# A change to a kernel

A Trainium2 kernel in raw Bass. Each change is traced through the code before it is run; then its result is given, and at the end why.

## The inputs

The reference program's inputs, by name, type and shape:

~~~text
L0_attn_emb: float32 [8, 256, 128]
L0_attn_W1: float32 [128, 128]
L0_attn_W2: float32 [128, 128]
L0_attn_W3: float32 [128, 128]
L0_attn_Wo: float32 [128, 128]
L0_ffn_Wqkv: float32 [6, 128, 3072]
L0_ffn_q_scale: float32 [6, 64]
L0_ffn_k_scale: float32 [6, 64]
L0_ffn_Wo: float32 [6, 1024, 128]
L0_ffn_ln_g: float32 [6, 128]
L0_ffn_ln_b: float32 [6, 128]
L0_ffn_W1: float32 [6, 128, 682]
L0_ffn_b1: float32 [6, 682]
L0_ffn_W2: float32 [6, 341, 128]
L0_ffn_b2: float32 [6, 128]
L0_c: float32 [8, 128]
L0_wmod: float32 [128, 768]
~~~

## The kernel

This version passes the check below. Parts that the changes do not touch are left out, as marked.

~~~python
from contextlib import ExitStack
import concourse.bass as bass
from concourse import mybir
ACT = mybir.ActivationFunctionType
ALU = mybir.AluOpType
AX = mybir.AxisListType
F32 = mybir.dt.float32
BF16 = mybir.dt.bfloat16
P = 128
B, N, E = 8, 256, 128
T = B * N
DEPTH = 6
AH, AD = 8, 16
AG = E // AD
AT = N // AH
H, D = 16, 64
INNER = H * D
W = 32
SPAN = 96
# ... lines 20 to 22 left out
ON = 66
OW = 96
HID = 341
HT = [(0, 128), (128, 128), (256, HID - 256)]
CH = 512
NC = T // CH
HP = N + 1
NEG = -1e30
CREDIT = 4
C_ID, C_MEAN, C_SUM2, C_MASK, C_ROPE, C_ROPE1 = 0, 128, 256, 384, 384 + 2 * SPAN, 384 + 2 * SPAN + 2 * 4 * D
C_END = C_ROPE1 + AG * AT
L_G, L_B, L_B2, L_BA, L_BG, L_END = 0, 1, 2, 3, 6, 9
def build(nc, xT, w1s, w2s, w3T, woT, cT, wmod, wqkv, scales, wo, params, w1, w2, consts, out):
    with ExitStack() as ctx:
        def sb(name, shape, dt=F32):
            return ctx.enter_context(nc.sbuf_tensor(name, shape, dt))
        def sem(name):
            return ctx.enter_context(nc.semaphore(name))
        cst = sb("cst", [P, C_END])
        ident = cst[:, C_ID:C_ID + P]
        mean_w = cst[:, C_MEAN:C_MEAN + P]
# ... lines 44 to 46 left out
        x1 = sb("x1", [P, T])
        h0 = sb("h0", [P, B * HP])
        h1 = sb("h1", [P, B * HP])
        mod = sb("mod", [P, 6, B])
        gate = sb("gate", [P, 2, B])
        wqkv_sb = sb("wqkv_sb", [P, 3 * INNER])
        wo_sb = sb("wo_sb", [P, INNER // P, E])
        w1_sb = sb("w1_sb", [P, 2 * HID])
        w2_sb = sb("w2_sb", [P, 3, E])
        par = sb("par", [P, L_END])
        scl = sb("scl", [P, 4, D])
        rope = sb("rope", [P, U, 4, D])
        k_t = sb("k_t", [P, U, H // 2, 2, SPAN])
        v_sb = sb("v_sb", [P, U, 2, H * VD + OW - VD])
        x_u = sb("x_u", [P, U, P])
        norm2 = sb("norm2", [P, 2 * H])
        norml = sb("norml", [P, 2 * H])
# ... lines 64 to 69 stand in the diff
            for s in shape:
                n *= s
            assert at + n <= 15 * 1024
            v = arena[:, at:at + n]
            if len(shape) == 2:
                v = v.rearrange("p (a b) -> p a b", a=shape[0])
            elif len(shape) == 3:
                v = v.rearrange("p (a b c) -> p a b c", a=shape[0], b=shape[1])
            return v
        t_cos = take(0, 2, INNER)
        t_sin = take(2048, 2, INNER)
        sq = take(4096, 2, INNER)
        q_t = take(6144, H // 2, P)
        s_sb = take(7168, 2, HC, SPAN)
# ... lines 84 to 96 stand in the diff
        a_raw = take(10240, 2, CH)
        a_w1 = take(11264, AG, 2 * AD)
        a_w2 = take(11520, AG, 2 * AD)
        a_w3 = take(11776, E)
        a_wo = take(11904, E)
        a_cT = take(12032, B)
        a_sil = take(12040, B)
        a_wm = take(12288, 6 * E)
        a_qs = sb("a_qs", [P, 2, P])
# ... lines 106 to 112 left out
        a_nmax = sb("a_nmax", [P, 8])
        a_den = sb("a_den", [P, 8])
        a_rden = sb("a_rden", [P, 8])
        ps = ctx.enter_context(nc.psum_tensor("ps", [P, 8, 512], F32))
        def pair_of_banks(g):
            return ps[:, 2 * g:2 * g + 2, :]
        names = """
        const_loaded x_loaded a_loaded mod_loaded w_a_loaded w_f_loaded w_q_loaded zeroed bf_ready
        silu_e silu_1 silu_r silu_ready mod_mm mod_ready gate_abs gate_sign
# ... lines 122 to 131 stand in the diff
        def ln_tensor(pe, src, ready, k):
            for c in range(NC):
                ready(pe, c)
# ... lines 135 to 170 stand in the diff
            sp.dma_start(cst[:, :], consts).then_inc(s["const_loaded"], 16)
            sp.dma_start(x1[:, :], xT).then_inc(s["x_loaded"], 16)
            sp.dma_start(a_cT, cT).then_inc(s["mod_loaded"], 16)
            sp.dma_start(a_wm, wmod).then_inc(s["mod_loaded"], 16)
            sp.dma_start(a_w1, w1s).then_inc(s["a_loaded"], 16)
            sp.dma_start(a_w2, w2s).then_inc(s["a_loaded"], 16)
            sp.dma_start(a_w3, w3T).then_inc(s["a_loaded"], 16)
            sp.dma_start(a_wo, woT).then_inc(s["a_loaded"], 16)
            sp.wait_ge(s["a_turned"], CREDIT + 32)
            with sp.Fori(0, DEPTH) as layer:
                sp.wait_ge(s["v_proj"], CREDIT + 16 * layer)
                sp.dma_start(wqkv_sb[:, :], wqkv[layer, :, :]).then_inc(s["w_q_loaded"], 16)
                sp.wait_ge(s["rope_ready"], CREDIT + layer)
                sp.dma_start(scl[:, :, :], scales[layer, :, :].unsqueeze(0).to_broadcast([P, 4, D]))\
                  .then_inc(s["w_q_loaded"], 16)
                sp.wait_ge(s["projected"], CREDIT + 16 * layer)
                sp.dma_start(wo_sb[:, :, :], wo[layer, :, :].rearrange("(c p) e -> p c e", p=P))\
                  .then_inc(s["w_a_loaded"], 16)
                sp.wait_ge(s["f_done"], CREDIT + NC * layer)
                sp.dma_start(w1_sb[:, :], w1[layer, :, :]).then_inc(s["w_f_loaded"], 16)
                sp.dma_start(w2_sb[:, 0:2, :], w2[layer, 0:256, :].rearrange("(c p) e -> p c e", p=P))\
# ... lines 192 to 200 stand in the diff
            pool.memset(v_sb[:, :, :, :], 1.0).then_inc(s["zeroed"], 1)
            pool.memset(k_t[:, :, :, :, :], 0.0).then_inc(s["zeroed"], 1)
            with pool.Fori(0, 2) as bb:
                with pool.Fori(0, AH) as head:
                    i = pool.snap(bb * AH + head)
                    col = pool.snap(bb * N + head * AT)
                    pool.wait_ge(s["a_scored"], CREDIT + 2 * i)
                    pool.wait_ge(s["a_k_ready"], AG)
                    for c in range(2):
                        pool.tensor_copy(a_qs[:, c, :].rearrange("p (g t) -> p g t", g=AG),
                                         a_q[:, :, bass.ds(col + 16 * c, 16)]).then_inc(s["a_staged"], 1)
                    pool.tensor_copy(a_ks[:, :].rearrange("p (g t) -> p g t", g=AG),
                                     a_k[:, :, bass.ds(col, AT)]).then_inc(s["a_staged"], 1)
# ... lines 214 to 217 left out
            pool.wait_ge(s["h0_ready"], B)
            def rotate(pair, m):
                n = 2 * pair + m
                for j in range(2):
                    pool.wait_ge(s["roped"], CREDIT + 4 * n + 2 * j + 2)
                    pool.tensor_tensor(t_cos[:, j, :], t_cos[:, j, :], t_sin[:, j, :], ALU.add)\
                        .then_inc(s["rope_added"], 1)
                pool.wait_ge(s["inverted"], CREDIT + n + 1)
                pool.wait_ge(s["rope_added"], CREDIT + 2 * n + 2)
# ... lines 227 to 247 stand in the diff
            pe.wait_ge(s["silu_ready"], 1)
            for k in range(6):
                mm = pe.matmul(ps[:, 7, B * k:B * k + B], a_wm[:, E * k:E * k + E], a_sil, start=True, stop=True)
            mm.then_inc(s["mod_mm"], 1)
            pe.wait_ge(s["mod_ready"], 1)
            pe.wait_ge(s["const_loaded"], 16)
# ... lines 254 to 256 left out
            pe.wait_ge(s["ln_scaled"], B)
            pe.wait_ge(s["a_loaded"], 64)
            for n, w in enumerate((a_w1, a_w2)):
                for g in range(AG):
# ... lines 261 to 263 left out
                    for j in range(4):
                        mm = pe.matmul(ps[32 * j:32 * j + 32, i % 4, :], w[:, g, :],
# ... lines 266 to 275 left out
            with pe.Fori(0, 2 * AH) as i:
                pe.wait_ge(s["a_staged"], 7 * i + 7)
                pe.wait_ge(s["a_v_ready"], CREDIT + 4 * i)
                for j in range(4):
                    mm = pe.matmul(ps[:, 6, P * j:P * j + P], a_hs[:, j, :, :].rearrange("p r t -> p (r t)"),
                                   a_w3, start=True, stop=True)
                mm.then_inc(s["a_v_mm"], 1)
                for half in range(2):
                    pe.wait_ge(s["a_exped"], CREDIT + 8 * i)
                    for q in range(4):
                        j, c = 2 * half + q // 2, q % 2
                        mm = pe.matmul(ps[:, 2 * half + q // 2, N * c:N * c + N],
# ... lines 288 to 290 left out
                for half in range(2):
                    pe.wait_ge(s["a_exped"], CREDIT + 8 * i + 4 * half + 4)
                    pe.wait_ge(s["a_pt_ready"], CREDIT + 2 * i + half)
                    for q in range(4):
                        for kh in range(2):
                            mm = pe.transpose(ps[:, 4 + q // 2, P * (2 * (q % 2) + kh):][:, 0:P],
# ... lines 297 to 317 left out
            def q_k(pair, m):
                n = 2 * pair + m
                pe.wait_ge(s["x_staged"], CREDIT + 2 * n + 2)
                for j, done in ((0, "q_proj"), (1, "k_proj")):
                    if j == 0:
                        pe.wait_ge(s["q_copied"], CREDIT + n)
                    else:
                        pe.wait_ge(s["k_copied"], CREDIT + 5 * pair + 3 * m)
                    for c in range(2):
                        mm = pe.matmul(ps[:, 2 * j + c, :], x_u[:, m, :],
                                       wqkv_sb[:, INNER * j + 512 * c:][:, 0:512], start=True, stop=True)
                    mm.then_inc(s[done], 1)
            def v(pair, m):
                n = 2 * pair + m
                pe.wait_ge(s["roped"], CREDIT + 4 * n + 2)
                pe.wait_ge(s["squared"], CREDIT + 2 * n + 2)
                for c in range(2):
                    mm = pe.matmul(ps[:, c, :], x_u[:, m, :], wqkv_sb[:, 2 * INNER + 512 * c:][:, 0:512],
                                   start=True, stop=True)
                mm.then_inc(s["v_proj"], 1)
# ... lines 338 to 350 left out
            def scores(pair, m):
# ... lines 352 to 354 left out
                for g in range(2):
# ... lines 356 to 359 left out
                    for c in range(2):
# ... lines 361 to 363 left out
                        for hh in range(4):
                            h = HC * g + 2 * hh + c
                            r = D * c
                            for j in range(2):
                                mm = pe.matmul(ps[64 * j:64 * j + 64, 4 + 2 * g + c, SPAN * hh:SPAN * hh + SPAN],
# ... lines 369 to 373 left out
            def turn_p(pair, m):
                n = 2 * pair + m
                for g in range(2):
                    pe.wait_ge(s["exped"], CREDIT + 2 * n + g + 1)
                    pe.wait_ge(s["centred"], CREDIT + 2 * n + g + 1)
                    for hh in range(HC):
                        mm = pe.transpose(ps[0:SPAN, 4 + 2 * g + hh // 4, P * (hh % 4):][:, 0:P],
                                          s_sb[:, g, hh, :], ident)
                    mm.then_inc(s["p_turned"], 1)
            def attend(pair, m):
                n = 2 * pair + m
                pe.wait_ge(s["v_copied"], CREDIT + 7 * pair + 3 + 4 * m)
                for g in range(2):
                    pe.wait_ge(s["p_copied"], CREDIT + 2 * n + g + 1)
                    for hh in range(HC):
                        h = HC * g + hh
                        for j in range(2):
                            mm = pe.matmul(ps[64 * j:64 * j + 64, 4 + 2 * g + hh // 4, OW * (hh % 4):][:, 0:ON],
# ... lines 392 to 395 left out
            def project(pair, m):
                n = 2 * pair + m
                pe.wait_ge(s["o_normed"], CREDIT + 2 * n + 2)
                for c in range(H // 2):
                    mm = pe.transpose(ps[:, 4 + c // 4, P * (c % 4):][:, 0:P], o_n[:, P * c:P * c + P], ident)
                mm.then_inc(s["o_turned"], 1)
            def project_out(pair, m):
                n = 2 * pair + m
                pe.wait_ge(s["o_copied"], CREDIT + n + 1)
                for c in range(H // 2):
                    mm = pe.matmul(ps[:, 6, 0:P], wo_sb[:, c, :], o_t[:, c, :], start=(c == 0),
                                   stop=(c == H // 2 - 1))
                mm.then_inc(s["projected"], 1)
            def step(pair, m, after):
                scores(pair, m)
                if after:
                    q_k(*after)
                turn_p(pair, m)
                if after:
                    v(*after)
                attend(pair, m)
                project(pair, m)
# ... lines 418 to 466 stand in the diff
            act.wait_ge(s["mod_loaded"], 32)
            act.activation(a_sil, a_cT, ACT.Exp, scale=-1.0).then_inc(s["silu_e"], 1)
            act.wait_ge(s["mod_mm"], 1)
            act.activation(mod[:, :, :].rearrange("p k b -> p (k b)"), ps[:, 7, 0:6 * B], ACT.Copy)\
               .then_inc(s["mod_ready"], 1)
            ln_scalar(act, 0)
            for g in range(AG):
                act.wait_ge(s["a_summed"], g + 1)
                act.activation(a_k[:, g, :], ps[:, 4 + g % 2, :], ACT.Copy).then_inc(s["a_k_ready"], 1)
            with act.Fori(0, 2 * AH) as i:
                act.wait_ge(s["a_v_mm"], i + 1)
                act.wait_ge(s["a_pv"], CREDIT + i)
# ... lines 479 to 483 left out
                for half in range(2):
                    act.wait_ge(s["a_negated"], 2 * i + half + 1)
                    act.wait_ge(s["a_turned"], CREDIT + 2 * i)
                    for q in range(4):
                        k = 4 * half + q
                        act.activation(a_p[:, k, :], ps[:, 2 * half + q // 2, N * (q % 2):][:, 0:N], ACT.Exp,
                                       bias=a_nmax[:, k:k + 1], scale=AH ** -0.5,
# ... lines 491 to 498 left out
            def squares(pair, m):
                n = 2 * pair + m
                act.wait_ge(s["k_proj"], CREDIT + n + 1)
                act.wait_ge(s["normed"], CREDIT + n)
                act.activation(sq[:, 1, :], pair_of_banks(1).rearrange("p a b -> p (a b)"),
                               ACT.Square).then_inc(s["squared"], 1)
                act.wait_ge(s["roped"], CREDIT + 4 * n + 2)
                act.activation(sq[:, 0, :], pair_of_banks(0).rearrange("p a b -> p (a b)"),
                               ACT.Square).then_inc(s["squared"], 1)
# ... lines 508 to 516 left out
            def copy_q_k(pair, m):
# ... lines 518 to 524 left out
                src = pair_of_banks(1).rearrange("p a (b c) -> p (a b) c", b=4)
# ... lines 526 to 531 left out
            def copy_v(pair, m):
# ... lines 533 to 546 left out
            def exps(pair, m):
                n = 2 * pair + m
                for g in range(2):
                    act.wait_ge(s["centred"], CREDIT + 2 * n + g + 1)
                    v = s_sb[:, g, :, :].rearrange("p h k -> p (h k)")
                    act.activation(v, v, ACT.Exp).then_inc(s["exped"], 1)
            def copy_p(pair, m):
                n = 2 * pair + m
                for g in range(2):
                    act.wait_ge(s["p_turned"], CREDIT + 2 * n + g + 1)
                    act.wait_ge(s["attended"], CREDIT + 2 * n)
                    act.activation(p_t[0:SPAN, HC * g:HC * g + HC, :].rearrange("p a b -> p (a b)"),
                                   pair_of_banks(2 + g)[0:SPAN].rearrange("p a b -> p (a b)"), ACT.Copy)\
                       .then_inc(s["p_copied"], 1)
            def copy_o(pair, m):
                n = 2 * pair + m
                act.wait_ge(s["o_turned"], CREDIT + n + 1)
                act.wait_ge(s["projected"], CREDIT + n)
                act.activation(o_t.rearrange("p a b -> p (a b)"),
                               pair_of_banks(2).rearrange("p a b -> p (a b)"), ACT.Copy)\
                   .then_inc(s["o_copied"], 1)
            def step(pair, m, after):
                exps(pair, m)
                if after:
                    squares(*after)
                copy_p(pair, m)
                if after:
                    copy_v(*after)
# ... lines 575 to 608 stand in the diff
                dve.sem_inc(s[name], CREDIT)
            dve.wait_ge(s["silu_e"], 1)
            dve.tensor_scalar(a_sil, a_sil, 1.0, None, ALU.add).then_inc(s["silu_1"], 1)
            dve.wait_ge(s["silu_1"], 1)
            dve.reciprocal(a_sil, a_sil).then_inc(s["silu_r"], 1)
            dve.wait_ge(s["silu_r"], 1)
            dve.tensor_tensor(a_sil, a_sil, a_cT, ALU.mult).then_inc(s["silu_ready"], 1)
            dve.wait_ge(s["const_loaded"], 16)
            dve.tensor_copy(ident_bf[:, :], ident).then_inc(s["bf_ready"], 1)
            dve.tensor_copy(mask_bf[:, :, :, :],
                            cst[:, C_MASK:C_MASK + U * SPAN].rearrange("p (m k) -> p m k", m=U)
                            .unsqueeze(2).to_broadcast([P, U, 4, SPAN])).then_inc(s["bf_ready"], 1)
# ... lines 621 to 629 left out
            dve.wait_ge(s["gate_abs"], 4)
            for n, k in enumerate((2, 5)):
                dve.scalar_tensor_tensor(gate[:, n, :], mod[:, k, :], -1.0, gate[:, n, :], ALU.add, ALU.mult)\
                   .then_inc(s["gate_sign"], 1)
            for k in (1, 4):
                dve.tensor_scalar(mod[:, k, :], mod[:, k, :], 1.0, None, ALU.add).then_inc(s["gate_sign"], 1)
# ... lines 636 to 642 stand in the diff
                                  mod[:, 0, b:b + 1], ALU.mult, ALU.add).then_inc(s["ln_scaled"], 1)
            dve.wait_ge(s["ln_scaled"], B)
            tab = cst[:, C_ROPE1:C_ROPE1 + AG * AT].rearrange("p (g t) -> p g t", g=AG)
            for n, dst in enumerate((a_q, a_k)):
                for g in range(AG):
                    i = n * AG + g
# ... lines 649 to 685 left out
                dve.sem_inc(s["ln_scaled"], 1)
# ... lines 687 to 690 left out
            def rope_products(pair, m):
# ... lines 692 to 706 left out
            def norms(pair, m):
                n = 2 * pair + m
                dve.wait_ge(s["squared"], CREDIT + 2 * n + 2)
                dve.wait_ge(s["logged"], CREDIT + n)
                dve.tensor_reduce(norm2[:, :], sq.rearrange("p a (h d) -> p (a h) d", h=H), AX.X, ALU.add)\
                   .then_inc(s["normed"], 1)
                dve.wait_ge(s["normed"], CREDIT + n + 1)
                dve.tensor_scalar(norm2[:, :], norm2[:, :], 1e-24, None, ALU.max).then_inc(s["guarded"], 1)
# ... lines 715 to 725 left out
            def normalise(pair, m, g):
# ... lines 727 to 737 left out
            def residual(pair, b, m):
                n = 2 * pair + m
                col = b * HP + (1 + P * m)
                dve.wait_ge(s["projected"], CREDIT + n + 1)
                dve.tensor_tensor(h1[:, bass.ds(col, P)], ps[:, 6, 0:P], h0[:, bass.ds(col, P)], ALU.add)\
                   .then_inc(s["att_done"], 1)
            def stage(b, m):
                col = b * HP + P * m
                dve.tensor_scalar(x_u[0:64, m, :], h0[0:64, bass.ds(col + 1, P)], 1.0, None, ALU.mult)\
                   .then_inc(s["x_staged"], 1)
                dve.tensor_scalar(x_u[64:128, m, :], h0[64:128, bass.ds(col, P)], 1.0, None, ALU.mult)\
                   .then_inc(s["x_staged"], 1)
            def scale_q(pair, m):
                n = 2 * pair + m
                dve.wait_ge(s["inverted"], CREDIT + n + 1)
                dve.wait_ge(s["rope_added"], CREDIT + 2 * n + 1)
                q = t_cos[:, 0, :].rearrange("p (h d) -> p h d", h=H)
                dve.tensor_tensor(q, q, rnorm[:, 0:H].unsqueeze(2).to_broadcast([P, H, D]), ALU.mult)\
                   .then_inc(s["q_scaled"], 1)
            def step(pair, b, m, after, ahead=None):
                centre(pair, m, 0)
                centre(pair, m, 1)
                if after:
                    rope_products(*after)
                    norms(*after)
                if ahead:
                    dve.wait_ge(s["v_proj"], CREDIT + 2 * pair + m + 1)
                    stage(b + 1, m)
                normalise(pair, m, 0)
                normalise(pair, m, 1)
# ... lines 768 to 820 stand in the diff
    c = np.zeros((P, C_END), f)
    c[:, C_ID:C_ID + P] = np.eye(P, dtype=f)
    c[:, C_MEAN:C_MEAN + P] = f(1 / 128)
    i = np.arange(P)
    c[:, C_SUM2:C_SUM2 + P] = (i[:, None] // 32 == i[None] // 32) & (i[:, None] % 16 == i[None] % 16)
    own = np.arange(SPAN)
# ... lines 827 to 836 left out
    scale = (base[None] ** power[:, None]).astype(f)
    cos, sin = np.cos(freqs), np.sin(freqs)
    for m in range(U):
        r = slice(P * m, P * m + P)
        for k, (a, x) in enumerate(((8 * cos * scale, 1), (8 * sin * scale, -1), (cos / scale, 1), (sin / scale, -1))):
            at = C_ROPE + D * (4 * m + k)
# ... lines 843 to 887 left out
~~~

## The check

Each version is built for the chip and then run in the instruction-level simulator with its race detector on. The run must end, and the outputs must be finite and agree with the reference within bounds. A version can fail by a data race, a semaphore race, a deadlock, NaN or inf, wrong values, a read of memory that it has not written, or a refusal by the build. The simulator fills memory that was never written with NaN and refuses most reads of bytes that still belong to an earlier tile.

## Change 1, to the kernel above

~~~diff
--- before.py
+++ after.py
@@ -64,6 +64,9 @@
         rnorm = sb("rnorm", [P, 2 * H])
         rmax = sb("rmax", [P, H])
         rden = sb("rden", [P, H])
+        f_x = sb("f_x", [P, 2, CH])
+        f_sq = sb("f_sq", [P, 2, CH])
+        f_xn = sb("f_xn", [P, NC, CH])
         arena = sb("arena", [P, 15 * 1024])
         def take(at, *shape):
             n = 1
@@ -84,13 +87,11 @@
         p_t = take(8704, H, P)
         o_n = take(11264, INNER)
         o_t = take(12288, H // 2, P)
-        f_x = take(0, NC, CH)
-        f_xc = take(2048, NC, CH)
-        f_sq = take(4096, NC, CH)
-        f_r = take(6144, NC, CH)
-        f_xn = take(8192, NC, CH)
-        f_g = take(10240, 3, CH)
-        f_a = take(11776, 3, CH)
+        f_g = take(7168, 3, CH)
+        f_a = take(8704, 3, CH)
+        ln_xc = take(2048, NC, CH)
+        ln_sq = take(4096, NC, CH)
+        ln_r = take(6144, NC, CH)
         a_h = take(0, T)
         a_q = take(2048, AG, T // 4)
         a_k = take(6144, AG, T // 4)
@@ -122,10 +123,11 @@
         ln_mean ln_centred ln_squared ln_var ln_log ln_rstd ln_normed ln_scaled
         a_proj a_roped a_summed a_k_ready a_staged a_v_mm a_v_ready a_scored a_maxed a_negated a_exped
         a_turned a_pt_ready a_pv a_recip a_o_ready a_out_mm x1_ready h0_ready
-        f_shifted f_up f_gated f_prod f_down f_done
+        f_shifted f_mean f_centred f_squared f_var f_log f_rstd f_normed f_scaled
+        f_gate_up f_value_up f_gated f_prod f_down f_done
         rope_ready x_staged q_proj k_proj v_proj squared roped normed guarded logged inverted
-        rope_added q_scaled k_scaled q_turned k_turned q_copied k_copied v_copied v_prev_loaded
-        scored maxed centred exped p_turned pp_turned p_copied pp_copied attended recip o_normed
+        rope_added q_scaled k_scaled q_turned k_turned q_copied k_copied v_copied
+        scored maxed centred exped p_turned p_copied attended recip o_normed
         o_turned o_copied projected att_done final_done stored
         """.split()
         s = {n: sem(n) for n in names}
@@ -135,36 +137,40 @@
                 pe.matmul(ps[:, c, :], mean_w, src[:, c, :], start=True, stop=True).then_inc(s["ln_mean"], 1)
             for c in range(NC):
                 pe.wait_ge(s["ln_squared"], NC * k + c + 1)
-                pe.matmul(ps[:, 4 + c, :], mean_w, f_sq[:, c, :], start=True, stop=True).then_inc(s["ln_var"], 1)
+                pe.matmul(ps[:, 4 + c, :], mean_w, ln_sq[:, c, :], start=True, stop=True).then_inc(s["ln_var"], 1)
         def ln_vector(dve, src, k):
             for c in range(NC):
                 dve.wait_ge(s["ln_mean"], NC * k + c + 1)
-                dve.tensor_tensor(f_xc[:, c, :], src[:, c, :], ps[:, c, :], ALU.subtract)\
+                dve.tensor_tensor(ln_xc[:, c, :], src[:, c, :], ps[:, c, :], ALU.subtract)\
                    .then_inc(s["ln_centred"], 1)
             for c in range(NC):
                 dve.wait_ge(s["ln_rstd"], NC * k + c + 1)
                 dve.wait_ge(s["ln_centred"], NC * k + c + 1)
-                dve.tensor_tensor(f_xc[:, c, :], f_xc[:, c, :], f_r[:, c, :], ALU.mult)\
+                dve.tensor_tensor(ln_xc[:, c, :], ln_xc[:, c, :], ln_r[:, c, :], ALU.mult)\
                    .then_inc(s["ln_normed"], 1)
         def ln_scalar(act, k):
             for c in range(NC):
                 act.wait_ge(s["ln_centred"], NC * k + c + 1)
-                act.activation(f_sq[:, c, :], f_xc[:, c, :], ACT.Square).then_inc(s["ln_squared"], 1)
+                act.activation(ln_sq[:, c, :], ln_xc[:, c, :], ACT.Square).then_inc(s["ln_squared"], 1)
             for c in range(NC):
                 act.wait_ge(s["ln_var"], NC * k + c + 1)
-                act.activation(f_r[:, c, :], ps[:, 4 + c, :], ACT.Ln, bias=1e-5).then_inc(s["ln_log"], 1)
+                act.activation(ln_r[:, c, :], ps[:, 4 + c, :], ACT.Ln, bias=1e-5).then_inc(s["ln_log"], 1)
                 act.wait_ge(s["ln_log"], NC * k + c + 1)
-                act.activation(f_r[:, c, :], f_r[:, c, :], ACT.Exp, scale=-0.5).then_inc(s["ln_rstd"], 1)
+                act.activation(ln_r[:, c, :], ln_r[:, c, :], ACT.Exp, scale=-0.5).then_inc(s["ln_rstd"], 1)
         x1_c = x1[:, :].rearrange("p (c t) -> p c t", c=NC)
         credited = """
-        f_shifted f_up f_gated f_prod f_down f_done rope_ready x_staged q_proj k_proj v_proj squared
-        roped normed guarded logged inverted rope_added q_scaled k_scaled q_turned k_turned q_copied
-        k_copied v_copied v_prev_loaded scored maxed centred exped p_turned pp_turned p_copied pp_copied
-        attended recip o_normed o_turned o_copied projected att_done a_scored a_exped a_v_ready
-        a_pt_ready a_o_ready a_pv a_turned
+        f_shifted f_mean f_centred f_squared f_var f_log f_rstd f_normed f_scaled
+        f_gate_up f_value_up f_gated f_prod f_down f_done
+        rope_ready x_staged q_proj k_proj v_proj squared roped normed guarded logged inverted
+        rope_added q_scaled k_scaled q_turned k_turned q_copied k_copied v_copied
+        scored maxed centred exped p_turned p_copied attended recip o_normed
+        o_turned o_copied projected att_done
+        a_scored a_exped a_v_ready a_pt_ready a_o_ready a_pv a_turned
         """.split()
         h0_b = h0[:, :].rearrange("p (b t) -> p b t", b=B)
         h1_b = h1[:, :].rearrange("p (b t) -> p b t", b=B)
+        def snap(engine, value):
+            return value if isinstance(value, int) else engine.snap(value)
         block = ctx.enter_context(nc.Block())
         @block.sync
         def _(sp):
@@ -192,9 +198,10 @@
                   .then_inc(s["w_f_loaded"], 16)
                 sp.dma_start(w2_sb[0:HT[2][1], 2, :], w2[layer, 256:HID, :]).then_inc(s["w_f_loaded"], 16)
                 sp.dma_start(par[:, :], params[layer, :, :]).then_inc(s["w_f_loaded"], 16)
-            sp.wait_ge(s["final_done"], B)
-            sp.dma_start(out, x1[:, :]).then_inc(s["stored"], 16)
-            sp.wait_ge(s["stored"], 16)
+            for c in range(NC):
+                sp.wait_ge(s["final_done"], 2 * c + 2)
+                sp.dma_start(out[:, CH * c:CH * c + CH], x1[:, CH * c:CH * c + CH]).then_inc(s["stored"], 16)
+            sp.wait_ge(s["stored"], 16 * NC)
         @block.gpsimd
         def _(pool):
             pool.memset(h0[:, :], 0.0).then_inc(s["zeroed"], 1)
@@ -227,21 +234,29 @@
                 k = t_cos[:, 1, :].rearrange("p (h d) -> p h d", h=H)
                 pool.tensor_tensor(k, k, rnorm[:, H:2 * H].unsqueeze(2).to_broadcast([P, H, D]), ALU.mult)\
                     .then_inc(s["k_scaled"], 1)
-            with pool.Fori(0, DEPTH) as layer:
-                first = pool.snap(layer * B)
+            def tables(layer):
                 pool.wait_ge(s["w_q_loaded"], 32 * layer + 32)
-                pool.wait_ge(s["f_done"], CREDIT + NC * layer)
+                pool.wait_ge(s["rope_added"], CREDIT + 32 * layer)
                 for m in range(U):
                     pool.tensor_tensor(rope[:, m, :, :],
                                        cst[:, C_ROPE + 4 * D * m:C_ROPE + 4 * D * (m + 1)]
                                        .rearrange("p (k d) -> p k d", k=4), scl[:, :, :], ALU.mult)
                 pool.drain().then_inc(s["rope_ready"], 1)
-                rotate(first, 0)
+            def layer_body(layer, more):
+                first = snap(pool, layer * B)
                 with pool.Fori(0, B - 1) as b:
                     pair = pool.snap(first + b)
                     rotate(pair, 1)
                     rotate(pair + 1, 0)
                 rotate(first + (B - 1), 1)
+                if more:
+                    tables(layer + 1)
+                    rotate(first + B, 0)
+            tables(0)
+            rotate(0, 0)
+            with pool.Fori(0, DEPTH - 1) as layer:
+                layer_body(layer, True)
+            layer_body(DEPTH - 1, False)
         @block.tensor
         def _(pe):
             pe.wait_ge(s["mod_loaded"], 32)
@@ -418,49 +433,102 @@
                 if after:
                     turn_q_k(*after)
                 project_out(pair, m)
-            pe.wait_ge(s["zeroed"], 3)
-            pe.wait_ge(s["bf_ready"], 2)
-            pe.wait_ge(s["h0_ready"], B)
-            with pe.Fori(0, DEPTH) as layer:
-                first = pe.snap(layer * B)
-                pe.wait_ge(s["w_q_loaded"], 32 * layer + 32)
-                pe.wait_ge(s["w_a_loaded"], 16 * layer + 16)
-                pe.wait_ge(s["f_done"], CREDIT + NC * layer)
-                q_k(first, 0)
-                v(first, 0)
-                turn_q_k(first, 0)
+            def mean(layer, c):
+                q = NC * layer + c
+                pe.wait_ge(s["f_shifted"], CREDIT + 2 * q + 2)
+                pe.wait_ge(s["f_centred"], CREDIT + q - 1)
+                pe.matmul(ps[:, c % 2, :], mean_w, f_x[:, c % 2, :], start=True, stop=True)\
+                  .then_inc(s["f_mean"], 1)
+            def variance(layer, c):
+                q = NC * layer + c
+                pe.wait_ge(s["f_squared"], CREDIT + q + 1)
+                pe.wait_ge(s["f_log"], CREDIT + q - 1)
+                pe.matmul(ps[:, 2 + c % 2, :], mean_w, f_sq[:, c % 2, :], start=True, stop=True)\
+                  .then_inc(s["f_var"], 1)
+            def last_step(layer, pair):
+                scores(pair, 1)
+                mean(layer, 0)
+                mean(layer, 1)
+                turn_p(pair, 1)
+                variance(layer, 0)
+                variance(layer, 1)
+                attend(pair, 1)
+                mean(layer, 2)
+                project(pair, 1)
+                variance(layer, 2)
+                project_out(pair, 1)
+            def feed_forward(layer, more):
+                first = NC * layer
+                def gate_up(c, i):
+                    at, size = HT[i]
+                    k = 3 * c + i
+                    pe.wait_ge(s["f_gated"], CREDIT + 3 * first + k - 1)
+                    pe.matmul(ps[0:size, 4 + k % 2, :], w1_sb[:, HID + at:HID + at + size], f_xn[:, c, :],
+                              start=True, stop=True).then_inc(s["f_gate_up"], 1)
+                def value_up(c, i):
+                    at, size = HT[i]
+                    pe.wait_ge(s["f_prod"], CREDIT + 3 * first + 3 * c + i)
+                    pe.matmul(ps[0:size, 6, :], w1_sb[:, at:at + size], f_xn[:, c, :],
+                              start=True, stop=True).then_inc(s["f_value_up"], 1)
+                def down(c, i):
+                    at, size = HT[i]
+                    pe.wait_ge(s["f_prod"], CREDIT + 3 * first + 3 * c + i + 1)
+                    if i == 0:
+                        pe.wait_ge(s["f_done"], CREDIT + first + c)
+                    mm = pe.matmul(ps[:, 7, :], w2_sb[0:size, i, :], f_a[0:size, i, :],
+                                   start=(i == 0), stop=(i == 2))
+                    if i == 2:
+                        mm.then_inc(s["f_down"], 1)
+                pe.wait_ge(s["w_f_loaded"], 64 * layer + 64)
+                for c in range(NC):
+                    if c == 3 and more:
+                        pe.wait_ge(s["w_q_loaded"], 32 * layer + 64)
+                        pe.wait_ge(s["w_a_loaded"], 16 * layer + 32)
+                        pe.wait_ge(s["f_centred"], CREDIT + first + NC)
+                        pe.wait_ge(s["f_log"], CREDIT + first + NC)
+                        q_k(layer * B + B, 0)
+                    pe.wait_ge(s["f_scaled"], CREDIT + first + c + 1)
+                    gate_up(c, 0)
+                    if c:
+                        down(c - 1, 2)
+                    else:
+                        pe.wait_ge(s["att_done"], CREDIT + 16 * layer + 16)
+                    value_up(c, 0)
+                    gate_up(c, 1)
+                    value_up(c, 1)
+                    down(c, 0)
+                    gate_up(c, 2)
+                    value_up(c, 2)
+                    down(c, 1)
+                    if c == 0:
+                        mean(layer, 3)
+                    if c == 1:
+                        variance(layer, 3)
+                down(NC - 1, 2)
+                if more:
+                    v(layer * B + B, 0)
+                    turn_q_k(layer * B + B, 0)
+            def layer_body(layer, more):
+                first = snap(pe, layer * B)
                 with pe.Fori(0, B - 1) as b:
                     pair = pe.snap(first + b)
                     step(pair, 0, (pair, 1))
                     step(pair, 1, (pair + 1, 0))
-                last = pe.snap(first + (B - 1))
+                last = snap(pe, first + (B - 1))
                 step(last, 0, (last, 1))
-                step(last, 1, None)
-                pe.wait_ge(s["w_f_loaded"], 64 * layer + 64)
-                pe.wait_ge(s["att_done"], CREDIT + 16 * layer + 16)
-                def shifted(pe, c):
-                    pe.wait_ge(s["f_shifted"], CREDIT + 2 * NC * layer + 2 * NC)
-                ln_tensor(pe, f_x, shifted, layer + 2)
-                for c in range(NC):
-                    n = NC * layer + c
-                    pe.wait_ge(s["ln_scaled"], n + 1 + B + B)
-                    if c == 0:
-                        pe.wait_ge(s["ln_rstd"], NC * layer + 3 * NC)
-                    if c:
-                        pe.wait_ge(s["f_gated"], CREDIT + 3 * n)
-                        pe.wait_ge(s["f_prod"], CREDIT + 3 * n)
-                    for k in range(2):
-                        for i, (at, size) in enumerate(HT):
-                            col = HID * (1 - k) + at
-                            pe.matmul(ps[0:size, 3 * (1 - k) + i, :], w1_sb[:, col:col + size], f_xn[:, c, :],
-                                      start=True, stop=True).then_inc(s["f_up"], 1)
-                    if c >= 2:
-                        pe.wait_ge(s["f_done"], CREDIT + n - 1)
-                    for i, (at, size) in enumerate(HT):
-                        pe.wait_ge(s["f_prod"], CREDIT + 3 * n + i + 1)
-                        mm = pe.matmul(ps[:, 6 + c % 2, :], w2_sb[0:size, i, :], f_a[0:size, i, :],
-                                       start=(i == 0), stop=(i == 2))
-                    mm.then_inc(s["f_down"], 1)
+                last_step(layer, last)
+                feed_forward(layer, more)
+            pe.wait_ge(s["zeroed"], 3)
+            pe.wait_ge(s["bf_ready"], 2)
+            pe.wait_ge(s["h0_ready"], B)
+            pe.wait_ge(s["w_q_loaded"], 32)
+            pe.wait_ge(s["w_a_loaded"], 16)
+            q_k(0, 0)
+            v(0, 0)
+            turn_q_k(0, 0)
+            with pe.Fori(0, DEPTH - 1) as layer:
+                layer_body(layer, True)
+            layer_body(DEPTH - 1, False)
         @block.scalar
         def _(act):
             act.preload_act_table_set("natural_log_exp_and_others")
@@ -575,34 +643,76 @@
                 copy_o(pair, m)
                 if after:
                     copy_q_k(*after)
-            act.wait_ge(s["zeroed"], 3)
-            with act.Fori(0, DEPTH) as layer:
-                act.preload_act_table_set("natural_log_exp_and_others")
-                first = act.snap(layer * B)
-                act.wait_ge(s["f_done"], CREDIT + NC * layer)
-                squares(first, 0)
-                copy_v(first, 0)
-                copy_q_k(first, 0)
+            def shift(layer, c):
+                act.wait_ge(s["att_done"], CREDIT + 16 * layer + 4 * c + 4)
+                act.wait_ge(s["f_centred"], CREDIT + NC * layer + c - 1)
+                act.activation(f_x[64:128, c % 2, :].rearrange("p (b t) -> p b t", b=2),
+                               h1_b[64:128, 2 * c:2 * c + 2, 0:N], ACT.Copy).then_inc(s["f_shifted"], 1)
+            def square(layer, c):
+                q = NC * layer + c
+                act.wait_ge(s["f_centred"], CREDIT + q + 1)
+                act.wait_ge(s["f_normed"], CREDIT + q - 1)
+                act.activation(f_sq[:, c % 2, :], f_xn[:, c, :], ACT.Square).then_inc(s["f_squared"], 1)
+            def inverse_deviation(layer, c):
+                q = NC * layer + c
+                act.wait_ge(s["f_var"], CREDIT + q + 1)
+                act.activation(f_sq[:, c % 2, :], ps[:, 2 + c % 2, :], ACT.Ln, bias=1e-5).then_inc(s["f_log"], 1)
+                act.wait_ge(s["f_log"], CREDIT + q + 1)
+                act.activation(f_sq[:, c % 2, :], f_sq[:, c % 2, :], ACT.Exp, scale=-0.5)\
+                   .then_inc(s["f_rstd"], 1)
+            def last_step(layer, pair):
+                shift(layer, 0)
+                shift(layer, 1)
+                exps(pair, 1)
+                square(layer, 0)
+                square(layer, 1)
+                copy_p(pair, 1)
+                shift(layer, 2)
+                inverse_deviation(layer, 0)
+                inverse_deviation(layer, 1)
+                copy_o(pair, 1)
+                square(layer, 2)
+                inverse_deviation(layer, 2)
+                shift(layer, 3)
+            def gates(layer, c):
+                for i, (at, size) in enumerate(HT):
+                    k = 3 * c + i
+                    act.wait_ge(s["f_gate_up"], CREDIT + 3 * NC * layer + k + 1)
+                    act.wait_ge(s["f_prod"], CREDIT + 3 * NC * layer + k - 2)
+                    act.activation(f_g[0:size, i, :], ps[0:size, 4 + k % 2, :], ACT.Gelu,
+                                   bias=par[0:size, L_BG + i:L_BG + i + 1]).then_inc(s["f_gated"], 1)
+            def feed_forward(layer, more):
+                act.wait_ge(s["attended"], CREDIT + 32 * layer + 32)
+                gates(layer, 0)
+                square(layer, 3)
+                gates(layer, 1)
+                inverse_deviation(layer, 3)
+                gates(layer, 2)
+                if more:
+                    squares(layer * B + B, 0)
+                gates(layer, 3)
+                if more:
+                    copy_v(layer * B + B, 0)
+                    copy_q_k(layer * B + B, 0)
+            def layer_body(layer, more):
+                first = snap(act, layer * B)
                 with act.Fori(0, B - 1) as b:
                     pair = act.snap(first + b)
                     step(pair, 0, (pair, 1))
                     step(pair, 1, (pair + 1, 0))
-                last = act.snap(first + (B - 1))
+                last = snap(act, first + (B - 1))
                 step(last, 0, (last, 1))
-                step(last, 1, None)
-                act.wait_ge(s["att_done"], CREDIT + 16 * layer + 16)
-                act.wait_ge(s["projected"], CREDIT + 16 * layer + 16)
-                for c in range(NC):
-                    act.activation(f_x[64:128, c, :].rearrange("p (b t) -> p b t", b=2),
-                                   h1_b[64:128, 2 * c:2 * c + 2, 0:N], ACT.Copy).then_inc(s["f_shifted"], 1)
-                ln_scalar(act, layer + 2)
-                for c in range(NC):
-                    n = NC * layer + c
-                    for i, (at, size) in enumerate(HT):
-                        act.wait_ge(s["f_up"], CREDIT + 6 * n + i + 1)
-                        act.wait_ge(s["f_prod"], CREDIT + 3 * n)
-                        act.activation(f_g[0:size, i, :], ps[0:size, 3 + i, :], ACT.Gelu,
-                                       bias=par[0:size, L_BG + i:L_BG + i + 1]).then_inc(s["f_gated"], 1)
+                last_step(layer, last)
+                feed_forward(layer, more)
+            act.wait_ge(s["zeroed"], 3)
+            act.preload_act_table_set("natural_log_exp_and_others")
+            squares(0, 0)
+            copy_v(0, 0)
+            copy_q_k(0, 0)
+            with act.Fori(0, DEPTH - 1) as layer:
+                act.preload_act_table_set("natural_log_exp_and_others")
+                layer_body(layer, True)
+            layer_body(DEPTH - 1, False)
         @block.vector
         def _(dve):
             for name in credited:
@@ -636,7 +746,7 @@
             dve.wait_ge(s["gate_sign"], 6)
             dve.wait_ge(s["x_loaded"], 16)
             ln_vector(dve, x1_c, 0)
-            xc = f_xc.rearrange("p c t -> p (c t)")
+            xc = ln_xc.rearrange("p c t -> p (c t)")
             for b in range(B):
                 dve.wait_ge(s["ln_normed"], b // 2 + 1)
                 dve.tensor_scalar(a_h[:, N * b:N * b + N], xc[:, N * b:N * b + N], mod[:, 1, b:b + 1],
@@ -768,53 +878,105 @@
                 if after:
                     scale_q(*after)
                 residual(pair, b, m)
-            with dve.Fori(0, DEPTH) as layer:
-                first = dve.snap(layer * B)
-                dve.wait_ge(s["v_proj"], CREDIT + 2 * first)
-                dve.wait_ge(s["f_done"], CREDIT + NC * layer)
-                stage(0, 0)
-                stage(0, 1)
-                dve.wait_ge(s["rope_ready"], CREDIT + layer + 1)
-                rope_products(first, 0)
-                norms(first, 0)
-                scale_q(first, 0)
+            def shift(layer, c):
+                q = NC * layer + c
+                dve.wait_ge(s["att_done"], CREDIT + 16 * layer + 4 * c + 4)
+                dve.wait_ge(s["f_centred"], CREDIT + q - 1)
+                dve.tensor_copy(f_x[0:64, c % 2, :].rearrange("p (b t) -> p b t", b=2),
+                                h1_b[0:64, 2 * c:2 * c + 2, 1:HP]).then_inc(s["f_shifted"], 1)
+            def subtract_mean(layer, c):
+                dve.wait_ge(s["f_mean"], CREDIT + NC * layer + c + 1)
+                dve.tensor_tensor(f_xn[:, c, :], f_x[:, c % 2, :], ps[:, c % 2, :], ALU.subtract)\
+                   .then_inc(s["f_centred"], 1)
+            def divide(layer, c):
+                q = NC * layer + c
+                dve.wait_ge(s["f_rstd"], CREDIT + q + 1)
+                dve.wait_ge(s["f_centred"], CREDIT + q + 1)
+                dve.tensor_tensor(f_xn[:, c, :], f_xn[:, c, :], f_sq[:, c % 2, :], ALU.mult)\
+                   .then_inc(s["f_normed"], 1)
+                dve.wait_ge(s["f_normed"], CREDIT + q + 1)
+                dve.tensor_scalar(f_xn[:, c, :], f_xn[:, c, :], par[:, L_G:L_G + 1], par[:, L_B:L_B + 1],
+                                  ALU.mult, ALU.add).then_inc(s["f_scaled"], 1)
+            def last_step(layer, pair):
+                shift(layer, 0)
+                shift(layer, 1)
+                centre(pair, 1, 0)
+                centre(pair, 1, 1)
+                subtract_mean(layer, 0)
+                subtract_mean(layer, 1)
+                shift(layer, 2)
+                dve.wait_ge(s["w_f_loaded"], 64 * layer + 64)
+                divide(layer, 0)
+                normalise(pair, 1, 0)
+                normalise(pair, 1, 1)
+                subtract_mean(layer, 2)
+                divide(layer, 1)
+                residual(pair, B - 1, 1)
+                shift(layer, 3)
+                divide(layer, 2)
+            def feed_forward(layer, more):
+                first = NC * layer
+                def product(c, i):
+                    size = HT[i][1]
+                    k = 3 * first + 3 * c + i
+                    dve.wait_ge(s["f_gated"], CREDIT + k + 1)
+                    dve.wait_ge(s["f_value_up"], CREDIT + k + 1)
+                    dve.wait_ge(s["f_down"], CREDIT + first + c)
+                    dve.scalar_tensor_tensor(f_a[0:size, i, :], ps[0:size, 6, :],
+                                             par[0:size, L_BA + i:L_BA + i + 1], f_g[0:size, i, :],
+                                             ALU.add, ALU.mult).then_inc(s["f_prod"], 1)
+                def add(c):
+                    dve.wait_ge(s["f_down"], CREDIT + first + c + 1)
+                    dve.scalar_tensor_tensor(h0_b[:, 2 * c:2 * c + 2, 1:HP],
+                                             ps[:, 7, :].rearrange("p (b t) -> p b t", b=2), par[:, L_B2:L_B2 + 1],
+                                             h1_b[:, 2 * c:2 * c + 2, 1:HP], ALU.add, ALU.add)\
+                       .then_inc(s["f_done"], 1)
+                dve.wait_ge(s["attended"], CREDIT + 32 * layer + 32)
+                for c in range(NC):
+                    for i in range(3):
+                        product(c, i)
+                        if c == 3 and i == 1 and more:
+                            norms(layer * B + B, 0)
+                    if c == 0:
+                        subtract_mean(layer, 3)
+                    if c == 2 and more:
+                        dve.wait_ge(s["rope_ready"], CREDIT + layer + 2)
+                        rope_products(layer * B + B, 0)
+                    add(c)
+                    if c == 0 and more:
+                        dve.wait_ge(s["f_done"], CREDIT + first + 1)
+                        dve.wait_ge(s["v_proj"], CREDIT + 16 * layer + 16)
+                        stage(0, 0)
+                        stage(0, 1)
+                    if c == 1:
+                        divide(layer, 3)
+                    if not more:
+                        dve.wait_ge(s["f_done"], CREDIT + first + c + 1)
+                        for b in (2 * c, 2 * c + 1):
+                            dve.scalar_tensor_tensor(x1[:, N * b:N * b + N], h0[:, HP * b + 1:HP * b + HP],
+                                                     gate[:, 1, b:b + 1], x1[:, N * b:N * b + N],
+                                                     ALU.mult, ALU.add).then_inc(s["final_done"], 1)
+                if more:
+                    scale_q(layer * B + B, 0)
+            def layer_body(layer, more):
+                first = snap(dve, layer * B)
                 with dve.Fori(0, B - 1) as b:
                     pair = dve.snap(first + b)
                     step(pair, b, 0, (pair, 1), ahead=True)
                     step(pair, b, 1, (pair + 1, 0), ahead=True)
-                last = dve.snap(first + (B - 1))
+                last = snap(dve, first + (B - 1))
                 step(last, B - 1, 0, (last, 1))
-                step(last, B - 1, 1, None)
-                dve.wait_ge(s["att_done"], CREDIT + 16 * layer + 16)
-                for c in range(NC):
-                    dve.tensor_copy(f_x[0:64, c, :].rearrange("p (b t) -> p b t", b=2),
-                                    h1_b[0:64, 2 * c:2 * c + 2, 1:HP]).then_inc(s["f_shifted"], 1)
-                dve.wait_ge(s["f_shifted"], CREDIT + 2 * NC * layer + 2 * NC)
-                dve.wait_ge(s["w_f_loaded"], 64 * layer + 64)
-                ln_vector(dve, f_x, layer + 2)
-                for c in range(NC):
-                    dve.wait_ge(s["ln_normed"], NC * layer + 2 * NC + c + 1)
-                    dve.tensor_scalar(f_xn[:, c, :], f_xc[:, c, :], par[:, L_G:L_G + 1], par[:, L_B:L_B + 1],
-                                      ALU.mult, ALU.add).then_inc(s["ln_scaled"], 1)
-                for c in range(NC):
-                    n = NC * layer + c
-                    for i, (at, size) in enumerate(HT):
-                        dve.wait_ge(s["f_gated"], CREDIT + 3 * n + i + 1)
-                        dve.wait_ge(s["f_up"], CREDIT + 6 * n + 3 + i + 1)
-                        dve.wait_ge(s["f_down"], CREDIT + n)
-                        dve.scalar_tensor_tensor(f_a[0:size, i, :], ps[0:size, i, :],
-                                                 par[0:size, L_BA + i:L_BA + i + 1], f_g[0:size, i, :],
-                                                 ALU.add, ALU.mult).then_inc(s["f_prod"], 1)
-                    dve.wait_ge(s["f_down"], CREDIT + n + 1)
-                    v = h1_b[:, 2 * c:2 * c + 2, 1:HP]
-                    dve.scalar_tensor_tensor(h0_b[:, 2 * c:2 * c + 2, 1:HP], ps[:, 6 + c % 2, :].rearrange("p (b t) -> p b t", b=2),
-                                             par[:, L_B2:L_B2 + 1], v, ALU.add, ALU.add)\
-                       .then_inc(s["f_done"], 1)
-            dve.wait_ge(s["f_done"], CREDIT + NC * DEPTH)
-            for b in range(B):
-                dve.scalar_tensor_tensor(x1[:, N * b:N * b + N], h0[:, HP * b + 1:HP * b + HP],
-                                         gate[:, 1, b:b + 1], x1[:, N * b:N * b + N], ALU.mult, ALU.add)\
-                   .then_inc(s["final_done"], 1)
+                last_step(layer, last)
+                feed_forward(layer, more)
+            stage(0, 0)
+            stage(0, 1)
+            dve.wait_ge(s["rope_ready"], CREDIT + 1)
+            rope_products(0, 0)
+            norms(0, 0)
+            scale_q(0, 0)
+            with dve.Fori(0, DEPTH - 1) as layer:
+                layer_body(layer, True)
+            layer_body(DEPTH - 1, False)
 def constants():
     import numpy as np
     f = np.float32
~~~

### Trace

1. The hunks in order:
 - SBUF: new `f_x` and `f_sq` ([P, 2, CH]) and `f_xn` ([P, NC, CH]).
 - Arena: `f_g` at 7168, `f_a` at 8704; `ln_xc`, `ln_sq`, `ln_r` at 2048, 4096, 6144.
 - Names and credits: new `f_mean` through `f_scaled`, `f_gate_up`, `f_value_up`; some old names are dropped.
 - The buffers of the `ln_*` helpers renamed; a `snap` helper for plain ints.
 - SP: the output is stored in four pieces behind `final_done`.
 - Pool: `tables` for the next layer, and the last layer is peeled.
 - PE: `mean` (banks 0, 1), `variance` (banks 2, 3), `gate_up` (4, 5), `value_up` (6), `down` (7), woven into `last_step` and `feed_forward`.
 - ACT: `shift` of partitions 64 to 127, `square`, `inverse_deviation`, `gates`.
 - DVE: `shift` of partitions 0 to 63, `subtract_mean`, `divide`, product and add.

2. Space and arena. The growth is 4 + 4 + 8 = 16 KiB per partition against about 208 KiB usable. The printed tensors, arena included, come to roughly 150 KiB, so there is room. `f_g` covers 7168 to 8704, the same words as `s_sb`; `f_a` covers 8704 to 10240, within `p_t`. Next-layer work during the feed-forward uses `t_cos`, `t_sin`, `sq`, `q_t`, all below 7168. That closes.

3. Does `f_g` overwrite `s_sb` while PE still transposes it? ACT's `feed_forward` first runs `act.wait_ge(s["attended"], CREDIT + 32 * layer + 32)`, and 16 steps times two groups make 32. `attended` comes after `turn_p`. DVE carries the same wait before `f_a`. That closes.

4. Pool tables. `pool.wait_ge(s["rope_added"], CREDIT + 32 * layer)` holds the rewrite of `rope` until all 16 steps of two adds each are done. `rope_added` follows `roped`, so the products have read the table. For layer 0 the credit satisfies it. DVE waits `rope_ready` at CREDIT + layer + 2 before the next layer's products, which matches one increment per `tables` call.

5. PSUM in the feed-forward. `gate_up(0, 0)` writes bank 4 after `project_out`, which waits `o_copied`, so ACT has read banks 4 and 5. `value_up(0, 0)` writes bank 6 after `att_done` reaches CREDIT + 16 * layer + 16, so the residual has read it. For k = 2, bank 4 again, the wait is `f_gated` at base + 1, so tile 0 has been read. `down(c, 0)` waits `f_done` at first + c, so for c >= 1 bank 7 is free; for c = 0 `project` has waited `o_normed`, so `normalise` has read it. `q_k` at c = 3 waits for `f_centred` and `f_log` at first + NC, which frees banks 0 to 3. These close.

6. Slots of two. `f_x[:, c % 2]` is refilled behind `f_centred` at CREDIT + q - 1: for c = 2 this means subtraction 0 has finished, and that subtraction follows `f_mean` 0. `square` of c = 2 waits `f_normed` at base + 1, so `divide` 0 has read `f_sq` slot 0. For q = 0 the threshold is 3, below the credit of 4. These close.

7. The count in `f_shifted`. Two engines raise it by one per chunk: ACT with `f_x[64:128, c % 2, :]` and DVE with `f_x[0:64, c % 2, :]`. PE's `mean` waits `pe.wait_ge(s["f_shifted"], CREDIT + 2 * q + 2)`. In layer 0, q = 0, the threshold is 6, two increments above the credit. Must those two be one from each engine?

8. ACT's `last_step` begins `shift(layer, 0)`, `shift(layer, 1)`. Their waits are `att_done` at 8 and 12, and `f_centred` at 3 and 4. By then seven batches of two residuals have run or nearly so, giving at least 4 + 14, and `f_centred` is 4 from the credit. Both pass with no dependence on DVE's shifts. ACT alone can therefore bring `f_shifted` from 4 to 6.

9. Does something else hold ACT's second shift, or PE's mean, behind DVE's first shift? DVE issues its own `shift(layer, 0)` after `residual(last, 0)`, and before `centre(pair, 1, 0)`. The residual of step 0 waits `projected` from `project_out`. ACT reaches its shifts after `copy_o(last, 0)` and `copy_q_k(last, 1)`, and neither of those needs a DVE shift. PE reaches `mean` after `scores(pair, 1)`. Some of its waits are left out, but those lines are unchanged, and the previous version had no per-chunk shift at this point: its `f_shifted` work came only after all the residuals. The furthest DVE event that scores could need is the residual that frees bank 6, which precedes the shift. Nothing printed orders DVE's shift 0 before the mean except `f_shifted` itself.

10. A possible order follows: ACT shifts 0 and 1 finish, `f_shifted` is 6, and PE's mean 0 starts with partitions 0 to 63 of `f_x` slot 0 unwritten or half written. In layer 0 those bytes have never been written; in later layers they hold old chunk 2. In the mirrored order, DVE finishes both of its shifts first and ACT's half is missing. For q = 1 the threshold 8 needs all four increments, and ACT's shift 2 waits on `f_centred` of 0, so the first mean is the open place. Chunk 2 against 3 is closer: ACT's shift 3 waits `f_centred` 1 and all four `att_done` pairs, and a shift by one engine ahead of the other remains possible there as well.

11. The removed code waited for `CREDIT + 2 * NC * layer + 2 * NC`, all eight increments, which no subset could meet. The new wait is for a part of a count raised by two unsynchronised engines. The skill overview says the engines run in parallel and synchronise only through semaphores, so issue order on ACT tells nothing about DVE.

12. Other counters of the feed-forward: `f_centred`, `f_normed`, `f_scaled`, `f_prod` and `f_done` come from DVE only; `f_squared`, `f_log`, `f_rstd` and `f_gated` from ACT only; `f_mean`, `f_var`, `f_gate_up`, `f_value_up` and `f_down` from PE only. `final_done` is DVE only, and `stored` is awaited at its total. These have no such ambiguity. No wait cycle appeared in the interleaving of `product`, `down` and `add`.

13. Weighing. The one open fault is the wait in `mean` on `f_shifted`, which different increments can meet. Its consequence would be a data race on `f_x`, but the mark of it is the ambiguous semaphore wait, present on any timing, while the stale data appears only on some. The forecast is a semaphore race reported on `f_shifted`, with a data race on `f_x` as the second possibility.

Verdict before the run: it fails with a semaphore race (chance of passing: 10 in 100).

### Result

The version failed with a semaphore race.

~~~text
SemaphoreRace: PE (I-1296) waits for semaphore $144 f_shifted >= 6, which can be met by Activation (I-2710) (incremented it to 5), Activation (I-2717) (incremented it to 6) and also by DVE (I-3723) (incremented it to 7), DVE (I-3730) (incremented it to 8): on hardware the wait may pass after either.
~~~

## Trying a fix

Steps 7 to 10 found this fault: the PE wait for `f_shifted` >= 6 is `mean(0, 0)`, whose count Activation alone can meet with its increments to 5 and 6 before either DVE shift. DVE needs a counter of its own, and `mean` must wait for one increment per chunk from each engine.

~~~diff
--- before.py
+++ after.py
@@ -123,5 +123,5 @@
         ln_mean ln_centred ln_squared ln_var ln_log ln_rstd ln_normed ln_scaled
         a_proj a_roped a_summed a_k_ready a_staged a_v_mm a_v_ready a_scored a_maxed a_negated a_exped
-        a_turned a_pt_ready a_pv a_recip a_o_ready a_out_mm x1_ready h0_ready
+        a_turned a_pt_ready a_pv a_recip a_o_ready a_out_mm x1_ready h0_ready f_shifted_lo
         f_shifted f_mean f_centred f_squared f_var f_log f_rstd f_normed f_scaled
         f_gate_up f_value_up f_gated f_prod f_down f_done
@@ -160,4 +160,5 @@
         x1_c = x1[:, :].rearrange("p (c t) -> p c t", c=NC)
         credited = """
+        f_shifted_lo
         f_shifted f_mean f_centred f_squared f_var f_log f_rstd f_normed f_scaled
         f_gate_up f_value_up f_gated f_prod f_down f_done
@@ -436,5 +437,6 @@
             def mean(layer, c):
                 q = NC * layer + c
-                pe.wait_ge(s["f_shifted"], CREDIT + 2 * q + 2)
+                pe.wait_ge(s["f_shifted"], CREDIT + q + 1)
+                pe.wait_ge(s["f_shifted_lo"], CREDIT + q + 1)
                 pe.wait_ge(s["f_centred"], CREDIT + q - 1)
                 pe.matmul(ps[:, c % 2, :], mean_w, f_x[:, c % 2, :], start=True, stop=True)\
@@ -884,5 +886,5 @@
                 dve.wait_ge(s["f_centred"], CREDIT + q - 1)
                 dve.tensor_copy(f_x[0:64, c % 2, :].rearrange("p (b t) -> p b t", b=2),
-                                h1_b[0:64, 2 * c:2 * c + 2, 1:HP]).then_inc(s["f_shifted"], 1)
+                                h1_b[0:64, 2 * c:2 * c + 2, 1:HP]).then_inc(s["f_shifted_lo"], 1)
             def subtract_mean(layer, c):
                 dve.wait_ge(s["f_mean"], CREDIT + NC * layer + c + 1)
~~~

Each counter now has one engine behind it after the credit, and each engine raises it once per chunk, so CREDIT + q + 1 on both means that both halves of chunk q are in `f_x`. The slot waits on `f_centred` stay as they are. The patch costs one more semaphore. The main risk is a second fault in the woven feed-forward or in a left-out line that this race hid; the printed waits show none. Chance of passing: 76 in 100.

The patched version passed the check.

The run confirms that the race on `f_shifted` is gone and that no second fault shows in the check; the patched version was not run on a chip. The patch cures the fault: `mean` now needs one half from each engine, which the matmul over all 128 partitions requires. It adds no wait between the two shifts and keeps the per-chunk overlap, at the price of one semaphore. No other printed counter needs the same mend.

## Why change 1 failed

The rule that decides the case comes from the message: a wait that different unordered increments can meet is refused. The removed code waited for all eight increments of a layer, a count that no subset could reach.

A chip would be exposed too: the Trainium skill's overview says that engines are unsynchronised except through semaphores, and the matmul reads all 128 partitions. Wrong data on a chip: not run.

The trace in hindsight. Steps 7, 8, 10 and 11 decided it, and step 8's order is the one in the message. Two side claims are false. Step 10 says for chunks 2 and 3 "a shift by one engine ahead of the other remains possible there as well". In layer 0, shift 3 on either engine waits for `att_done` at 20, all sixteen residuals, and the last one needs `project_out`, which PE issues after `mean(layer, 2)`; it cannot stand in there.

Step 12 says "`f_squared`, `f_log`, `f_rstd` and `f_gated` from ACT only": DVE also raises each by CREDIT through `dve.sem_inc(s[name], CREDIT)`, as it does PE's new counters. Step 2's "roughly 150 KiB" rests partly on unprinted sizes, and step 9 on unchanged waits left out. The failing run settles that those waits do not order the halves.

To carry over. When a wait for all increments of a counter becomes a wait per chunk, check whether several engines raise that counter and whether any other set of its increments can meet the threshold. An increment that the wait did not count is safe when it is ordered after the wait or after the increments that the wait counted; one engine running ahead alone, as here, is the plainest case where it is ordered after neither.
